# A change to a kernel

A Trainium2 kernel in raw Bass. Each change is traced through the code before it is run; then its result is given, and at the end why.

## The inputs

From the reference program:

~~~python
kernel_name = 'mk_flamingo_gated_d4_seqx_r8_027d01'
~~~

The reference program's inputs, by name, type and shape:

~~~text
x: float32 [32, 128, 128]
ctx_1024: float32 [32, 77, 128]
g_xattn: float32 [4]
g_ffn: float32 [4]
L0_xattn_Wq: float32 [128, 128]
L0_xattn_bq: float32 [128]
L0_xattn_Wk: float32 [128, 128]
L0_xattn_bk: float32 [128]
L0_xattn_Wv: float32 [128, 128]
L0_xattn_bv: float32 [128]
L0_xattn_Wo: float32 [128, 128]
L0_xattn_bo: float32 [128]
L0_ffn_router_w: float32 [8, 128]
L0_ffn_w1: float32 [8, 128, 512]
L0_ffn_w2: float32 [8, 512, 128]
L1_xattn_sim_alpha: float32 [1]
L1_xattn_sim_beta: float32 [1]
L1_ffn_router_w: float32 [8, 128]
L1_ffn_router_b: float32 [8]
L1_ffn_w1: float32 [8, 128, 512]
L1_ffn_b1: float32 [8, 512]
L1_ffn_w2: float32 [8, 512, 128]
L1_ffn_b2: float32 [8, 128]
L1_ffn_gamma: float32 [128]
L1_ffn_beta: float32 [128]
L2_xattn_Wq: float32 [128, 128]
L2_xattn_Wk: float32 [128, 128]
L2_xattn_Wv: float32 [128, 128]
L2_xattn_Wo: float32 [128, 128]
L2_ffn_m1: float32 [128, 64]
L2_ffn_m2: float32 [64, 8, 64]
L2_ffn_mb: float32 [8, 64]
L2_ffn_w1: float32 [128, 8, 64]
L2_ffn_w2: float32 [64, 8, 128]
L2_ffn_b2: float32 [128]
L3_xattn_gamma_media: float32 [128]
L3_xattn_beta_media: float32 [128]
L3_xattn_gamma_lat: float32 [128]
L3_xattn_beta_lat: float32 [128]
L3_xattn_Wq: float32 [128, 1024]
L3_xattn_bq: float32 [1024]
L3_xattn_Wkv: float32 [128, 2048]
L3_xattn_bkv: float32 [2048]
L3_xattn_Wo: float32 [1024, 128]
L3_xattn_bo: float32 [128]
L3_ffn_Wg: float32 [128, 8]
L3_ffn_Ws1: float32 [128, 256]
L3_ffn_Ws3: float32 [128, 256]
L3_ffn_Ws2: float32 [256, 128]
L3_ffn_We1: float32 [8, 128, 256]
L3_ffn_We3: float32 [8, 128, 256]
L3_ffn_We2: float32 [8, 256, 128]
~~~

## The kernel

This version passes the check below. Parts that the changes do not touch are left out, as marked.

~~~python
from contextlib import ExitStack
import concourse.bass as bass
from concourse import mybir
ALU = mybir.AluOpType
ACT = mybir.ActivationFunctionType
AX = mybir.AxisListType
F32 = mybir.dt.float32
BF16 = mybir.dt.bfloat16
F32R = mybir.dt.float32r
B = 32
S = 128
D = 128
KC = 77
HEADS = 16
DK = D // HEADS
HG = 4
NG = HEADS // HG
GB = 4
NGB = B // GB
GT = GB * S
E0, F0 = 8, 512
MX, MY, ML = 8, 64, 64
E3, F3 = 8, 256
H3 = 8
KV = KC + S
EPS = 1e-5
VPAD = D // HG + DK
DEPTH = 6
HALVES = 2
HBATCH = B // HALVES
TILE = 256
TILES = HBATCH * S * 2 // TILE + E0 - 1
SLOTS = TILES * TILE
PGROUPS = HBATCH // GB
SLOT_ROWS = 23
def wait(eng, sem, value):
    if isinstance(value, int) and value <= 0:
        return
    eng.wait_ge(sem, value)
def pipeline(eng, step, n=B):
    step(-1, 1, True, False, False)
    step(0, 0, True, True, False)
    step(1, 1, True, True, True)
    with eng.Fori(0, (n - 4) // 2) as i:
        step(i * 2 + 2, 0, True, True, True)
        step(i * 2 + 3, 1, True, True, True)
    step(n - 2, 0, True, True, True)
    step(n - 1, 1, False, True, True)
    step(n, 0, False, False, True)
def pipeline4(eng, step, n=B):
    for i in range(-1, 4):
        step(i, i % 2, True, i >= 0, i >= 1, i >= 2)
    with eng.Fori(0, (n - 6) // 2) as i:
        step(i * 2 + 4, 0, True, True, True, True)
        step(i * 2 + 5, 1, True, True, True, True)
    for i in range(n - 2, n + 2):
        step(i, i % 2, i < n - 1, i < n, i <= n, True)
class Memory:
    pass
def row_of(ap):
    return ap.partition_broadcast(128)
def column_of(ap):
    return ap.rearrange("(p a) -> p a", a=1)
def allocate(nc, ctx):
    def sb(name, shape, dtype=F32):
        return ctx.enter_context(nc.sbuf_tensor(name, shape, dtype))
    m = Memory()
    m.x = sb("x_residual", [S, B, D])
    m.ctx = sb("context_rows", [KC, B, D])
    m.ctx_t = sb("context_transposed", [D, B * KC])
    m.moments = sb("x_moments", [S, B, 6])
    m.mean2 = sb("x_mean_doubled", [S, B])
    m.halves = sb("x_halves_difference", [S, B])
    m.var = sb("x_variance", [S, B])
    m.sd = sb("x_deviation", [S, B])
    m.rstd = sb("x_rstd", [S, B])
    m.shift = sb("x_shift", [S, B])
    m.eps = sb("layernorm_eps", [128, 1])
    m.unused = sb("unused_outputs", [128, 32])
    m.unused_columns = iter(range(32))
    m.one = sb("one", [128, 1])
    m.ident = sb("identity", [128, 128])
    m.ident_bf = sb("identity_bf16", [128, 128], BF16)
    m.group_mask = sb("head_in_group_mask", [128, HG])
    m.gate = sb("tanh_gates", [128, 8])
    m.down = sb("descending_count", [128, 128])
    m.earlier = sb("earlier_rows", [128, 128], BF16)
    m.all_ones = sb("all_ones", [128, 128], BF16)
    m.continues = sb("same_expert_as_before", [128, E0 * HBATCH])
    m.ones8 = sb("ones_by_expert", [128, E0])
    m.tile_number = sb("tile_number", [1, TILES])
    m.scattered = {n: [ctx.enter_context(nc.semaphore(f"scattered_{h}_ffn{n}")) for h in range(HALVES)] for n in (0, 3)}
    m.gathered = {n: [ctx.enter_context(nc.semaphore(f"gathered_{k}_ffn{n}")) for k in range(4)] for n in (0, 3)}
    m.zeros = sb("zeros", [128, SLOT_ROWS, D])
    m.sorted_x = [nc.dram_tensor(f"sorted_x_{h}", (SLOTS, D), F32, kind="Internal").ap() for h in range(HALVES)]
    m.sorted_y = [nc.dram_tensor(f"sorted_y_{h}", (SLOTS, D), F32, kind="Internal").ap() for h in range(HALVES)]
    m.psum = ctx.enter_context(nc.psum_tensor("psum", [128, 8, 512], F32))
    m.wq0, m.wk0, m.wv0, m.wo0 = (sb(f"L0_w{c}", [D, D]) for c in "qkvo")
    m.wq2, m.wk2, m.wv2, m.wo2 = (sb(f"L2_w{c}_transposed", [D, D]) for c in "qkvo")
    m.w2_raw = sb("L2_weights_raw", [D, 4, D])
    m.bias_columns = sb("L0_bias_columns", [D, 3])
    m.row_bo0 = sb("L0_bo_row", [128, D])
    m.router_raw = sb("L0_router_raw", [E0, D])
    m.router_t = sb("L0_router_transposed", [D, E0])
    m.wg3 = sb("L3_router", [D, E3])
    m.alpha_beta = sb("L1_alpha_beta", [S, 2])
    m.up1, m.down1 = sb("L1_w_up", [D, F0]), sb("L1_w_down", [128, F0 // 128, D])
    m.b1_columns = sb("L1_b1_columns", [128, F0 // 128])
    m.row_b2, m.row_gamma, m.row_beta = (sb(f"L1_{n}_row", [S, D]) for n in ("b2", "gamma", "beta"))
    m.m1, m.m2 = sb("L2_m1", [D, ML]), sb("L2_m2_and_mb", [ML + 1, MX * MY])
    m.w1_2, m.w2_2 = sb("L2_w1", [D, MX * MY]), sb("L2_w2", [128, MX * MY // 128, D])
    m.row_b2_2 = sb("L2_b2_row", [S, D])
    m.wq3, m.wkv3, m.wo3 = sb("L3_wq", [D, H3 * D]), sb("L3_wkv", [D, 2, H3 * D]), sb("L3_wo", [D, H3, D])
    m.b_rows3 = sb("L3_bias_rows", [H3, 2, D])
    m.row_out3 = sb("L3_output_bias_row", [S, D])
    m.rows3 = sb("L3_norm_rows", [S, 4, D])
    m.c_moments = sb("context_moments", [KC, B, 6])
    return m
def later_loads(m, a):
    loads = [(m.alpha_beta[:, 0:1], row_of(a["L1_xattn_sim_alpha"])), (m.alpha_beta[:, 1:2], row_of(a["L1_xattn_sim_beta"])),
             (m.up1[:, :], a["L1_ffn_w1"][0]), (m.down1[:, :, :], a["L1_ffn_w2"][0].rearrange("(c f) d -> f c d", f=128))]
    loads += [(m.b1_columns[:, c:c + 1], column_of(a["L1_ffn_b1"][0, c * 128:(c + 1) * 128])) for c in range(F0 // 128)]
    loads += [(m.row_b2[:, :], row_of(a["L1_ffn_b2"][0])), (m.row_gamma[:, :], row_of(a["L1_ffn_gamma"])),
              (m.row_beta[:, :], row_of(a["L1_ffn_beta"]))]
    loads += [(m.m1[:, :], a["L2_ffn_m1"]), (m.m2[0:ML, :], a["L2_ffn_m2"].rearrange("l x y -> l (x y)")),
              (m.m2[ML:ML + 1, :], a["L2_ffn_mb"].rearrange("(o x) y -> o (x y)", o=1)),
              (m.w1_2[:, :], a["L2_ffn_w1"].rearrange("d x y -> d (x y)")), (m.row_b2_2[:, :], row_of(a["L2_ffn_b2"]))]
    w2_blocks = a["L2_ffn_w2"].rearrange("y (c i) d -> i y c d", i=2)
    loads += [(m.w2_2[i * MY:(i + 1) * MY, :, :], w2_blocks[i]) for i in range(2)]
    loads += [(m.wq3[:, :], a["L3_xattn_Wq"]), (m.wkv3[:, :, :], a["L3_xattn_Wkv"].rearrange("d (t n) -> d t n", t=2)),
              (m.wo3[:, :, :], a["L3_xattn_Wo"].rearrange("(h c) d -> c h d", c=D)),
              (m.b_rows3[:, 0, :], a["L3_xattn_bq"].rearrange("(h c) -> h c", c=D)),
              (m.b_rows3[:, 1, :], a["L3_xattn_bkv"][H3 * D:2 * H3 * D].rearrange("(h c) -> h c", c=D)),
              (m.row_out3[:, :], row_of(a["L3_xattn_bo"]))]
    loads += [(m.rows3[:, i, :], row_of(a[f"L3_xattn_{n}"])) for i, n in enumerate(("gamma_media", "beta_media", "gamma_lat", "beta_lat"))]
    return loads
def prepare(nc, ctx, m, a):
    def sem(name):
        return ctx.enter_context(nc.semaphore(name))
    ctx_loaded, small_loaded, w_loaded = (sem(n) for n in ("ctx_loaded", "small_loaded", "w_loaded"))
    blank, ident_ready, mask_ready, down_ready = (sem(n) for n in ("blank", "ident_ready", "mask_ready", "down_ready"))
    identb_ready, tanh_done = sem("identb_ready"), sem("tanh_done")
    tr_done, tr_read = sem("tr_done"), sem("tr_read")
    gated = sem("gated")
    zero_ready = sem("zero_ready")
    m.scratch_cleared = sem("scratch_cleared")
    m.later_loaded = sem("later_loaded")
    m.later_count = 16 * len(later_loads(m, a))
    NT = B // GB
    LOADS_X = 4
    x_loaded = [sem(f"x_loaded_{q}") for q in range(LOADS_X)]
    with nc.Block() as block:
        @block.sync
        def _(sync):
            for q in range(LOADS_X):
                rows = slice(q * B // LOADS_X, (q + 1) * B // LOADS_X)
                sync.dma_start(m.x[:, rows, :], a["x"][rows].rearrange("b s d -> s b d")).then_inc(x_loaded[q], 16)
            sync.dma_start(m.w2_raw[:, 0, :], a["L2_xattn_Wq"]).then_inc(w_loaded, 16)
            sync.dma_start(m.w2_raw[:, 1, :], a["L2_xattn_Wk"]).then_inc(w_loaded, 16)
            sync.dma_start(m.w2_raw[:, 2, :], a["L2_xattn_Wv"]).then_inc(w_loaded, 16)
            sync.dma_start(m.w2_raw[:, 3, :], a["L2_xattn_Wo"]).then_inc(w_loaded, 16)
            sync.dma_start(m.router_raw[:, :], a["L0_ffn_router_w"]).then_inc(w_loaded, 16)
            for to, of in later_loads(m, a):
                sync.dma_start(to, of).then_inc(m.later_loaded, 16)
            sync.wait_ge(zero_ready, 1)
            for half in range(HALVES):
                for q in range(SLOTS // (128 * SLOT_ROWS)):
                    rows = m.sorted_x[half][q * 128 * SLOT_ROWS:(q + 1) * 128 * SLOT_ROWS, :].rearrange("(p r) d -> p r d", p=128)
                    sync.dma_start(rows, m.zeros[:, :, :]).then_inc(m.scratch_cleared, 16)
            sync.wait_ge(small_loaded, 16 * 11)
# ... lines 171 to 197 left out
        def _(pool):
# ... lines 199 to 205 left out
            nc.gpsimd.memset(m.zeros[:, :, :], 0.0).then_inc(zero_ready, 1)
            nc.gpsimd.iota(m.tile_number[:, :], [[1, TILES]], base=0, channel_multiplier=0,
                           allow_small_or_imprecise_dtypes=True).then_inc(down_ready, 1)
            nc.gpsimd.iota(m.down[:, :], [[-1, 128]], base=128, channel_multiplier=0,
# ... lines 210 to 246 left out
def preload(nc, m, func):
    column = next(m.unused_columns)
    nc.scalar.activation(m.unused[:, column:column + 1], m.one[:, 0:1], func)
def variance_of_x(nc, m, dve, parts_ready, var_ready):
    even_mean, even_m2, odd_mean, odd_m2 = (m.moments[:, :, c] for c in (1, 2, 4, 5))
    nc.vector.tensor_tensor(m.mean2[:, :], even_mean, odd_mean, ALU.add).then_inc(parts_ready, 1)
    nc.vector.tensor_tensor(m.halves[:, :], even_mean, odd_mean, ALU.subtract).then_inc(parts_ready, 1)
    nc.vector.tensor_tensor(m.var[:, :], even_m2, odd_m2, ALU.add).then_inc(parts_ready, 1)
    dve.wait_ge(parts_ready, 3)
    nc.vector.scalar_tensor_tensor(m.halves[:, :], m.halves[:, :], 0.25, m.halves[:, :], ALU.mult, ALU.mult).then_inc(parts_ready, 1)
    dve.wait_ge(parts_ready, 4)
    nc.vector.scalar_tensor_tensor(m.var[:, :], m.var[:, :], 1.0 / D, m.halves[:, :], ALU.mult, ALU.add).then_inc(var_ready, 1)
def rstd_of_x(nc, m, dve, sd_ready, rstd_ready, shift_ready):
    dve.wait_ge(sd_ready, 1)
    nc.vector.reciprocal(m.rstd[:, :], m.sd[:, :]).then_inc(rstd_ready, 1)
    dve.wait_ge(rstd_ready, 1)
    nc.vector.scalar_tensor_tensor(m.shift[:, :], m.mean2[:, :], -0.5, m.rstd[:, :], ALU.mult, ALU.mult).then_inc(shift_ready, 1)
    dve.wait_ge(shift_ready, 1)
def head_attention(nc, m, sem, layer, w, clear):
# ... lines 266 to 275 left out
    with ExitStack() as ctx:
        def sb(name, shape, dtype=F32):
            return ctx.enter_context(nc.sbuf_tensor(f"{name}_{layer}", shape, dtype))
# ... lines 279 to 290 left out
        def scores_view():
            t = m.psum[:, 0:NG, 0:HG * KC]
            return t.rearrange("p j (h k) -> p k j h", k=KC) if over_heads else t.rearrange("p j (h k) -> p j h k", k=KC)
        def per_row(t, par):
            return t[:, par, :] if over_heads else t[:, par, :].rearrange("p (j h) -> p j h", h=HG)
# ... lines 296 to 321 left out
                def copy_group(b, g):
                    wait(act, s["pt_in_psum"], (b - 1) * NG + g + 1)
                    wait(act, s["ot_in_psum"], b - 1)
                    nc.scalar.copy(pt[:, g * HG:(g + 1) * HG, :],
                                   m.psum[0:KC, 4 + g % 2, :].rearrange("p (h s) -> p h s", s=S)).then_inc(pt_read[g], 1)
# ... lines 327 to 412 left out
                def transposes(b, nxt, g):
                    if g >= 2:
                        wait(pe, pt_read[g - 2], b)
                    else:
                        wait(pe, pt_read[g + 2], b - 1)
                    wait(pe, s["probs_ready"], (b - 1) * NG + g + 1)
                    for h in range(HG):
                        last = nc.tensor.transpose(m.psum[0:KC, 4 + g % 2, h * S:(h + 1) * S], e[:, nxt, g * HG + h, :], m.ident[:, :])
                    last.then_inc(s["pt_in_psum"], 1)
# ... lines 422 to 429 left out
                            last = nc.tensor.matmul(m.psum[:, j, 0:HG * KC], qt[rows, par, :],
                                                    ktm[rows, par, :, :].rearrange("p h k -> p (h k)"), start=True, stop=True)
                        last.then_inc(s["scores_done"], 1)
                    if front:
                        wait(pe, s["xn_ready"], b + 2)
                        wait(pe, s["q_ready"], b + 1)
                        wait(pe, s["k_ready"], b + 1)
                        wait(pe, s["v_ready"], b)
                        nc.tensor.transpose(m.psum[:, 6, 0:S], xn[:, nxt, :], m.ident[:, :]).then_inc(s["xt_in_psum"], 1)
                    if tail:
                        wait(pe, s["ot_ready"], b - 1)
                        nc.tensor.matmul(m.psum[:, 7, S:2 * S], ot[:, :], wo[:, :], start=True, stop=True).then_inc(s["y_done"], 1)
                    if back:
                        transposes(b, nxt, 0)
                        transposes(b, nxt, 1)
                    if middle:
                        wait(pe, s["negmax_ready"], b + 1)
                        for j in range(NG):
                            nm = negmax[:, par, :]
                            nm = nm.unsqueeze(1) if over_heads else nm[:, j * HG:(j + 1) * HG].unsqueeze(2)
                            last = nc.tensor.matmul(m.psum[:, j, 0:HG * KC].rearrange("p (h k) -> p h k", k=KC), m.ident_bf[:, :],
                                                    nm.to_broadcast([S, HG, KC]), start=False, stop=True, skip_group_check=True)
                        last.then_inc(s["shifted"], 1)
                    if front:
                        wait(pe, s["xt_ready"], b + 2)
                    if middle:
                        wait(pe, s["ct_ready"], b + 1)
                        if not front:
                            wait(pe, s["k_ready"], b + 1)
                            wait(pe, s["v_ready"], b)
                        nc.tensor.matmul(m.psum[0:KC, 6, 3 * S:4 * S], cts[:, par, :], wv[:, :], start=True, stop=True).then_inc(s["v_in_psum"], 1)
                    if front:
                        nc.tensor.matmul(m.psum[:, 6, S:2 * S], wq[:, :], xt[:, nxt, :], start=True, stop=True)
                        wait(pe, s["ct_ready"], b + 2)
                        nc.tensor.matmul(m.psum[:, 6, 2 * S:2 * S + KC], wk[:, :], cts[:, nxt, :], start=True, stop=True)\
                            .then_inc(s["proj_in_psum"], 1)
                    if back:
                        transposes(b, nxt, 2)
                        transposes(b, nxt, 3)
                        wait(pe, s["v_ready"], b)
                        wait(pe, s["x_done"], b - 1)
                        wait(pe, s["ot_ready"], b - 1)
                        for pair in ((0, 1), (2, 3)):
                            for g in pair:
                                wait(pe, pt_read[g], b)
                            for h in range(HG):
                                for g in pair:
                                    at = (g * HG + h) * VPAD - h * DK
                                    lhs = vpad[:, nxt, :, :].rearrange("p h c -> p (h c)")[:, at:at + 32]
                                    last = nc.tensor.matmul(m.psum[32 * g:32 * g + 32, 7, 0:S], lhs, pt[:, g * HG + h, :],
                                                            start=(h == 0), stop=(h == HG - 1), skip_group_check=True)
                        last.then_inc(s["ot_in_psum"], 1)
                pipeline4(pe, step)
def sparse_experts(nc, m, sem, layer, router_t, packed, shared_weights, clear, out=None):
    hidden = F0 if layer == 0 else F3
    chunks = hidden // 128
    sides = 1 if layer == 0 else 2
    shared = shared_weights is not None
    down_at = sides * hidden
    names = ("parts_ready var_ready sd_ready rstd_ready shift_ready xn_ready xt_in_psum xts_ready logits_in_psum "
             "exp_wanted exp_ready picked counted ranked tiles_known scale_ready "
             "tile_loaded_0 tile_loaded_1 tile_loaded_2 tile_loaded_3 tile_loaded_4 tile_loaded_5 sorted_t_in_psum sorted_t_ready hidden_in_psum silu_ready hidden_ready "
             "y_in_psum y_ready y_stored_0 y_stored_1 combined link "
             "shared_loaded shared_hidden shared_silu shared_hid_ready shared_y shared_added stored")
    s = {n: sem(f"{n}_ffn{layer}") for n in names.split()}
    scattered, gathered = m.scattered[layer], m.gathered[layer]
    tile_loaded = [s[f"tile_loaded_{k}"] for k in range(DEPTH)]
    y_stored = [s[f"y_stored_{k}"] for k in range(2)]
    gate = m.gate[:, 4 + layer:5 + layer]
    LOADS = 2
    NTILES = HALVES * TILES
    LAG = 4
    with ExitStack() as ctx:
        def sb(name, shape, dtype=F32):
            return ctx.enter_context(nc.sbuf_tensor(f"{name}_ffn{layer}", shape, dtype))
        xn = sb("xn", [S, B, D])
        xts = sb("xt", [D, B * S if shared else 2 * GT])
        probs = sb("probs", [S, HALVES, HBATCH, E0])
        work, rec = sb("work", [S, HBATCH]), sb("weight_recip", [S, HBATCH])
        top = sb("top_probs", [S, 2, HBATCH])
        pick = sb("pick", [S, 2, HBATCH, E0])
        either = sb("picked_either", [S, HALVES, HBATCH * E0], BF16)
        total = sb("batch_totals", [S, E0, HBATCH])
        upto = sb("running_totals", [S, E0, HBATCH])
        count_i = sb("expert_tiles_int", [S, E0], mybir.dt.int32)
        count = sb("expert_tiles", [S, E0])
        first = sb("expert_first_tile", [S, E0])
        last = sb("expert_tiles_upto", [S, E0])
        rank = sb("slot_by_expert", [S, E0, HBATCH])
        product = sb("slot_products", [S, HBATCH, E0])
        slot_f = sb("slot_float", [S, 2, HBATCH])
        slot = sb("slot", [S, HALVES, 2, HBATCH], mybir.dt.uint32)
        weight = sb("expert_weight", [S, HALVES, 2, HBATCH])
        work_row = sb("tile_experts_passed", [1, TILES])
        passed = sb("tile_passed", [1, TILES, E0])
        expert = sb("tile_expert", [1, HALVES, TILES], mybir.dt.int32)
        xs = sb("sorted_rows", [128, DEPTH, TILE // 128, D])
        w = sb("tile_weights", [128, DEPTH, down_at + chunks * D])
        xst = sb("sorted_transposed", [D, 2, TILE])
        silu = sb("silu", [128, 2, TILE]) if layer == 3 else None
        hid = sb("hidden", [128, 2, chunks, TILE])
        y = sb("expert_rows", [128, 2, TILE // 128, D])
        yg = sb("gathered_rows", [S, 4, 2, D])
        if shared:
            su, sd_ = sb("shared_w_up", [D, sides, hidden]), sb("shared_w_down", [128, chunks, D])
            ssilu = sb("shared_silu", [128, 2, GT])
            shid = sb("shared_hidden", [128, 2, chunks, GT])
            third = sb("gate_third", [S, 1])
        def routing(half, which):
            bank, at = 4 + half // (HALVES // 2), half % (HALVES // 2) * 256 + which * HBATCH * E0
            return m.psum[:, bank, at:at + HBATCH * E0]
        def counts_of(half, which):
            return routing(half, 1 + which)
        def logits_of(half):
            return routing(half, 0)
        with nc.Block() as block:
            @block.sync
            def _(sync):
                if shared:
                    ws1, ws3, ws2 = shared_weights
                    sync.dma_start(su[:, 0, :], ws1).then_inc(s["shared_loaded"], 16)
                    sync.dma_start(su[:, 1, :], ws3).then_inc(s["shared_loaded"], 16)
                    sync.dma_start(sd_[:, :, :], ws2.rearrange("(c f) d -> f c d", f=128)).then_inc(s["shared_loaded"], 16)
                def load(n):
                    k, half, j = n % DEPTH, n // TILES, n % TILES
                    if j == 0:
                        sync.wait_ge(s["tiles_known"], half + 1)
                    e = sync.value_load(expert[0:1, half, j:j + 1], min_val=0, max_val=E0 - 1)
                    if n >= DEPTH:
                        sync.wait_ge(s["y_in_psum"], n - DEPTH + 1)
                    sync.dma_start(w[:, k, :], packed[bass.ds(e, 1)].rearrange("o p c -> p (o c)")).then_inc(tile_loaded[k], 16)
                    if j == 0:
                        sync.wait_ge(scattered[half], 16 * 2 * HBATCH)
                    sync.dma_start(xs[:, k, :, :], m.sorted_x[half][j * TILE:(j + 1) * TILE, :].rearrange("(u p) d -> p u d", p=128))\
                        .then_inc(tile_loaded[k], 16)
                def keep(n):
                    sync.wait_ge(s["y_ready"], n + 1)
                    sync.dma_start(m.sorted_y[n // TILES][n % TILES * TILE:(n % TILES + 1) * TILE, :].rearrange("(u p) d -> p u d", p=128), y[:, n % 2, :, :])\
                        .then_inc(y_stored[n % 2], 16)
                for n in range(NTILES + DEPTH):
                    if n < NTILES:
                        load(n)
                    if n >= DEPTH:
                        keep(n - DEPTH)
                if out is not None:
                    for g in range(NGB):
                        sync.wait_ge(s["combined"], (g + 1) * GB)
                        rows = slice(g * GB, (g + 1) * GB)
                        sync.dma_start(out[rows].rearrange("b s d -> s b d"), m.x[:, rows, :]).then_inc(s["stored"], 16)
                    sync.wait_ge(s["stored"], 16 * NGB)
            @block.gpsimd
            def _(pool):
                clear(pool)
                pool.wait_ge(m.scratch_cleared, 16 * (HALVES * SLOTS // (128 * SLOT_ROWS)))
                for half in range(HALVES):
                    pool.wait_ge(s["ranked"], half + 1)
                    for b in range(HBATCH):
                        for k in range(2):
                            nc.gpsimd.indirect_dma_start(m.sorted_x[half][:, :], bass.IndirectOffsetOnAxis(slot[:, half, k, b:b + 1], 0),
                                                         xn[:, half * HBATCH + b, :], None).then_inc(scattered[half], 16)
                for half in range(HALVES):
                    done = (half + 1) * TILES
                    pool.wait_ge(y_stored[0], 16 * ((done + 1) // 2))
                    pool.wait_ge(y_stored[1], 16 * (done // 2))
                    for b in range(HBATCH):
                        n = half * HBATCH + b
                        if n >= 4:
                            pool.wait_ge(s["combined"], n - 3)
                        for k in range(2):
                            nc.gpsimd.indirect_dma_start(yg[:, n % 4, k, :], None, m.sorted_y[half][:, :],
                                                         bass.IndirectOffsetOnAxis(slot[:, half, k, b:b + 1], 0)).then_inc(gathered[n % 4], 16)
            @block.scalar
            def _(act):
                act.wait_ge(s["var_ready"], 1)
                nc.scalar.activation(m.sd[:, :], m.var[:, :], ACT.Sqrt, bias=m.eps[:, 0:1]).then_inc(s["sd_ready"], 1)
                preload(nc, m, ACT.Exp)
                def exponent(half):
                    act.wait_ge(s["exp_wanted"], half + 1)
                    nc.scalar.activation(probs[:, half, :, :], probs[:, half, :, :], ACT.Exp,
                                         scale=1.0 if layer == 0 else -1.0).then_inc(s["exp_ready"], 1)
                for g in range(NGB):
                    act.wait_ge(s["xt_in_psum"], g + 1)
                    if g >= 2 and not shared:
                        act.wait_ge(s["logits_in_psum"], g - 1)
                    at = g if shared else g % 2
                    nc.scalar.copy(xts[:, at * GT:(at + 1) * GT], m.psum[:, 6 + g % 2, :]).then_inc(s["xts_ready"], 1)
                    if g % PGROUPS == 0 and g > 0:
                        exponent(g // PGROUPS - 1)
                exponent(HALVES - 1)
                preload(nc, m, ACT.Gelu if layer == 0 else ACT.Silu)
                if shared:
                    for g in range(NGB):
                        for c in range(chunks):
                            act.wait_ge(s["shared_hidden"], g * chunks + c + 1)
                            if g * chunks + c >= 2:
                                act.wait_ge(s["shared_hid_ready"], g * chunks + c - 1)
                            nc.scalar.activation(ssilu[:, c, :], m.psum[:, c, :], ACT.Silu).then_inc(s["shared_silu"], 1)
                for n in range(NTILES):
                    par = n % 2
                    if layer == 0:
                        if n >= 2:
                            act.wait_ge(s["y_in_psum"], n - 1)
                        for half in range(2):
                            act.wait_ge(s["hidden_in_psum"], n * 2 + half + 1)
                            nc.scalar.activation(hid[:, par, 2 * half:2 * half + 2, :].rearrange("p c t -> p (c t)"), m.psum[:, 2 * par + half, :],
                                                 ACT.Gelu).then_inc(s["hidden_ready"], 1)
                    else:
                        act.wait_ge(s["hidden_in_psum"], n * 2 + 1)
                        if n >= 1:
                            act.wait_ge(s["hidden_ready"], n)
                        nc.scalar.activation(silu[:, :, :].rearrange("p c t -> p (c t)"), m.psum[:, 2 * par, :], ACT.Silu).then_inc(s["silu_ready"], 1)
                if out is None:
                    preload(nc, m, ACT.Sqrt)
            @block.vector
            def _(dve):
                variance_of_x(nc, m, dve, s["parts_ready"], s["var_ready"])
                if shared:
                    nc.vector.tensor_scalar(third[:, :], gate, 1.0 / 3.0, None, ALU.mult).then_inc(s["scale_ready"], 1)
                rstd_of_x(nc, m, dve, s["sd_ready"], s["rstd_ready"], s["shift_ready"])
                for g in range(NGB):
                    for t in range(GB):
                        at = g * GB + t
                        ins = nc.vector.tensor_scalar(xn[:, at, :], m.x[:, at, :], m.rstd[:, at:at + 1], m.shift[:, at:at + 1], ALU.mult, ALU.add)
                    ins.then_inc(s["xn_ready"], 1)
                wide = [S, HBATCH, E0]
                by_expert = [S, E0, HBATCH]
                count_links = [0]
                def link(ins):
                    count_links[0] += 1
                    ins.then_inc(s["link"], 1)
                    dve.wait_ge(s["link"], count_links[0])
                def spread(t):
                    return t.unsqueeze(2).to_broadcast(wide)
                down = m.down[:, 0:E0].unsqueeze(1).to_broadcast(wide)
                for half in range(HALVES):
                    p = probs[:, half, :, :]
                    raw = logits_of(half).rearrange("p (b e) -> p b e", e=E0)
                    dve.wait_ge(s["logits_in_psum"], (half + 1) * PGROUPS)
                    if layer == 0:
                        link(nc.vector.tensor_reduce(top[:, 0, :], raw, AX.X, ALU.max))
                        nc.vector.tensor_tensor(p, raw, spread(top[:, 0, :]), ALU.subtract).then_inc(s["exp_wanted"], 1)
                    else:
                        nc.vector.tensor_copy(p, raw).then_inc(s["exp_wanted"], 1)
                    dve.wait_ge(s["exp_ready"], half + 1)
                    if layer == 0:
                        link(nc.vector.tensor_reduce(work[:, :], p, AX.X, ALU.add))
                        link(nc.vector.reciprocal(rec[:, :], work[:, :]))
                        link(nc.vector.tensor_tensor(p, p, spread(rec[:, :]), ALU.mult))
                    else:
                        link(nc.vector.tensor_scalar(p, p, 1.0, None, ALU.add))
                        link(nc.vector.reciprocal(p, p))
                    for k in range(2):
                        pk = pick[:, k, :, :]
                        link(nc.vector.tensor_reduce(top[:, k, :], p, AX.X, ALU.max))
                        link(nc.vector.tensor_tensor(pk, p, spread(top[:, k, :]), ALU.is_ge))
                        link(nc.vector.tensor_tensor(pk, pk, down, ALU.mult))
                        link(nc.vector.tensor_reduce(work[:, :], pk, AX.X, ALU.max))
                        link(nc.vector.tensor_tensor(pk, pk, spread(work[:, :]), ALU.is_equal))
                        if k == 0:
                            link(nc.vector.scalar_tensor_tensor(p, pk, -4.0, p, ALU.mult, ALU.add))
                    nc.vector.tensor_tensor(either[:, half, :].rearrange("p (b e) -> p b e", e=E0), pick[:, 0, :, :], pick[:, 1, :, :], ALU.add)\
                        .then_inc(s["picked"], 1)
                    link(nc.vector.scalar_tensor_tensor(work[:, :], top[:, 0, :], 1e-9 if layer == 0 else 0.0, top[:, 1, :], ALU.add, ALU.add))
                    link(nc.vector.reciprocal(rec[:, :], work[:, :]))
                    link(nc.vector.tensor_scalar(rec[:, :], rec[:, :], gate, 1.0 if layer == 0 else 1.0 / 3.0, ALU.mult, ALU.mult))
                    link(nc.vector.tensor_tensor(weight[:, half, :, :], top[:, :, :], rec[:, :].unsqueeze(1).to_broadcast([S, 2, HBATCH]), ALU.mult))
                    dve.wait_ge(s["counted"], half + 1)
                    before = counts_of(half, 0).rearrange("p (b e) -> p e b", e=E0)
                    totals = counts_of(half, 1).rearrange("p (b e) -> p e b", e=E0)
                    link(nc.vector.tensor_copy(total[:, :, :], totals))
                    link(nc.vector.tensor_tensor_scan(upto[:, :, :].rearrange("p e b -> p (e b)"), m.continues[:, :],
                                                      total[:, :, :].rearrange("p e b -> p (e b)"), 0.0, ALU.mult, ALU.add))
                    link(nc.vector.tensor_scalar(count_i[:, :], upto[:, :, HBATCH - 1], float(TILE - 1), None, ALU.add))
                    link(nc.vector.tensor_scalar(count_i[:, :], count_i[:, :], TILE.bit_length() - 1, None, ALU.logical_shift_right))
                    link(nc.vector.tensor_copy(count[:, :], count_i[:, :]))
                    link(nc.vector.tensor_tensor_scan(last[:, :], m.ones8[:, :], count[:, :], 0.0, ALU.mult, ALU.add))
                    link(nc.vector.tensor_tensor(first[:, :], last[:, :], count[:, :], ALU.subtract))
                    link(nc.vector.tensor_tensor(upto[:, :, :], upto[:, :, :], total[:, :, :], ALU.subtract))
                    link(nc.vector.scalar_tensor_tensor(rank[:, :, :], first[:, :].unsqueeze(2).to_broadcast(by_expert), float(TILE), upto[:, :, :],
                                                        ALU.mult, ALU.add))
                    link(nc.vector.tensor_tensor(rank[:, :, :], rank[:, :, :], before, ALU.add))
                    for k in range(2):
                        link(nc.vector.tensor_tensor(product[:, :, :], rank[:, :, :].rearrange("p e b -> p b e"), pick[:, k, :, :], ALU.mult))
                        link(nc.vector.tensor_reduce(slot_f[:, k, :], product[:, :, :], AX.X, ALU.add))
                    nc.vector.tensor_copy(slot[:, half, :, :], slot_f[:, :, :]).then_inc(s["ranked"], 1)
                    link(nc.vector.tensor_tensor(passed[:, :, :], m.tile_number[:, :].unsqueeze(2).to_broadcast([1, TILES, E0]),
                                                 last[0:1, :].unsqueeze(1).to_broadcast([1, TILES, E0]), ALU.is_ge))
                    link(nc.vector.tensor_reduce(work_row[:, :], passed[:, :, :], AX.X, ALU.add))
                    nc.vector.tensor_scalar(expert[:, half, :], work_row[:, :], float(E0 - 1), None, ALU.min).then_inc(s["tiles_known"], 1)
                def combine(n):
                    half, b = n // HBATCH, n % HBATCH
                    dve.wait_ge(gathered[n % 4], 32 * (n // 4 + 1))
                    link(nc.vector.scalar_tensor_tensor(m.x[:, n, :], yg[:, n % 4, 0, :], weight[:, half, 0, b:b + 1], m.x[:, n, :], ALU.mult, ALU.add))
                    nc.vector.scalar_tensor_tensor(m.x[:, n, :], yg[:, n % 4, 1, :], weight[:, half, 1, b:b + 1], m.x[:, n, :], ALU.mult, ALU.add)\
                        .then_inc(s["combined"], 1)
                    if out is None:
                        dve.wait_ge(s["combined"], n + 1)
                        nc.vector.bn_stats(m.moments[:, n, :], m.x[:, n, :])
                if shared:
                    dve.wait_ge(s["scale_ready"], 1)
                    for g in range(NGB + 1):
                        if g < NGB:
                            for c in range(chunks):
                                dve.wait_ge(s["shared_silu"], g * chunks + c + 1)
                                if g >= 2:
                                    dve.wait_ge(s["shared_y"], g - 1)
                                nc.vector.tensor_tensor(shid[:, g % 2, c, :], ssilu[:, c, :], m.psum[:, 2 + c, :], ALU.mult).then_inc(s["shared_hid_ready"], 1)
                        if g >= 1:
                            dve.wait_ge(s["shared_y"], g)
                            xg = m.x[:, (g - 1) * GB:g * GB, :].rearrange("p b d -> p (b d)")
                            nc.vector.scalar_tensor_tensor(xg, m.psum[:, 4 + (g - 1) % 2, :], third[:, 0:1], xg, ALU.mult, ALU.add).then_inc(s["shared_added"], 1)
                    dve.wait_ge(s["shared_added"], NGB)
                def transposed(n):
                    dve.wait_ge(s["sorted_t_in_psum"], n + 1)
                    if n >= 2:
                        dve.wait_ge(s["hidden_in_psum"], (n - 1) * 2)
                    nc.vector.tensor_copy(xst[:, n % 2, :], m.psum[:, 6 + n % 2, 0:TILE]).then_inc(s["sorted_t_ready"], 1)
                def gated(n):
                    dve.wait_ge(s["hidden_in_psum"], n * 2 + 2)
                    dve.wait_ge(s["silu_ready"], n + 1)
                    if n >= 2:
                        dve.wait_ge(s["y_in_psum"], n - 1)
                    nc.vector.tensor_tensor(hid[:, n % 2, :, :].rearrange("p c t -> p (c t)"), silu[:, :, :].rearrange("p c t -> p (c t)"),
                                            m.psum[:, 2 * (n % 2) + 1, :], ALU.mult).then_inc(s["hidden_ready"], 1)
                transposed(0)
                if layer == 3:
                    gated(0)
                transposed(1)
                for n in range(NTILES):
                    if n + 1 < NTILES and layer == 3:
                        gated(n + 1)
                    if n + 2 < NTILES:
                        transposed(n + 2)
                    dve.wait_ge(s["y_in_psum"], n + 1)
                    if n >= 2:
                        dve.wait_ge(y_stored[n % 2], 16 * (n // 2))
                    nc.vector.tensor_copy(y[:, n % 2, :, :], m.psum[:, 4 + n % 2, 0:TILE].rearrange("p (u d) -> p u d", d=D)).then_inc(s["y_ready"], 1)
                    done, at = (n - LAG) // TILES, (n - LAG) % TILES
                    if done >= 1 and at < HBATCH:
                        combine((done - 1) * HBATCH + at)
                for n in range(B - HBATCH, B):
                    combine(n)
            @block.tensor
            def _(pe):
                def count_picks(half):
                    pe.wait_ge(s["picked"], half + 1)
                    nc.tensor.matmul(counts_of(half, 0), m.earlier[:, :], either[:, half, :], start=True, stop=True)
                    nc.tensor.matmul(counts_of(half, 1), m.all_ones[:, :], either[:, half, :], start=True, stop=True)\
                        .then_inc(s["counted"], 1)
# ... lines 779 to 794 left out
                if not shared:
                    count_picks(HALVES - 1)
                if shared:
                    pe.wait_ge(s["shared_loaded"], 48)
                    def shared_up(g):
                        for c in range(chunks):
                            if g >= 1:
                                pe.wait_ge(s["shared_hid_ready"], (g - 1) * chunks + c + 1)
                            for side in range(2):
                                mm = nc.tensor.matmul(m.psum[:, 2 * side + c, :], su[:, side, c * 128:(c + 1) * 128], xts[:, g * GT:(g + 1) * GT],
                                                      start=True, stop=True)
                            mm.then_inc(s["shared_hidden"], 1)
                    def shared_down(g):
                        pe.wait_ge(s["shared_hid_ready"], (g + 1) * chunks)
                        if g < 2:
                            pe.wait_ge(s["ranked"], (g + 1) * HALVES // 2)
                        else:
                            pe.wait_ge(s["shared_added"], g - 1)
                        for t in range(GB):
                            for c in range(chunks):
                                mm = nc.tensor.matmul(m.psum[:, 4 + g % 2, t * D:(t + 1) * D], shid[:, g % 2, c, t * S:(t + 1) * S], sd_[:, c, :],
                                                      start=(c == 0), stop=(c == chunks - 1))
                        mm.then_inc(s["shared_y"], 1)
                    shared_up(0)
                    count_picks(HALVES - 1)
                    for g in range(1, NGB):
                        shared_up(g)
                        shared_down(g - 1)
                    shared_down(NGB - 1)
                    pe.wait_ge(s["shared_added"], NGB)
                pe.wait_ge(s["ranked"], HALVES)
                def transposes(n):
                    pe.wait_ge(tile_loaded[n % DEPTH], 16 * LOADS * (n // DEPTH + 1))
                    if n >= 2:
                        pe.wait_ge(s["sorted_t_ready"], n - 1)
                    for u in range(TILE // 128):
                        mm = nc.tensor.transpose(m.psum[:, 6 + n % 2, u * 128:(u + 1) * 128], xs[:, n % DEPTH, u, :], m.ident[:, :])
                    mm.then_inc(s["sorted_t_in_psum"], 1)
                def up(n):
                    pe.wait_ge(s["sorted_t_ready"], n + 1)
                    if n >= 2:
                        pe.wait_ge(s["hidden_ready"], (n - 1) * (2 if layer == 0 else 1))
                    for half in range(2):
                        for c in range(2):
                            at = (2 * half + c) * 128
                            mm = nc.tensor.matmul(m.psum[:, 2 * (n % 2) + half, c * TILE:(c + 1) * TILE], w[:, n % DEPTH, at:at + 128], xst[:, n % 2, :], start=True, stop=True)
                        mm.then_inc(s["hidden_in_psum"], 1)
                def down(n):
                    pe.wait_ge(s["hidden_ready"], (n + 1) * (2 if layer == 0 else 1))
                    if n >= 2:
                        pe.wait_ge(s["y_ready"], n - 1)
                    for u in range(TILE // 128):
                        for c in range(chunks):
                            mm = nc.tensor.matmul(m.psum[:, 4 + n % 2, u * D:(u + 1) * D], hid[:, n % 2, c, u * 128:(u + 1) * 128],
                                                  w[:, n % DEPTH, down_at + c * D:down_at + (c + 1) * D], start=(c == 0), stop=(c == chunks - 1))
                    mm.then_inc(s["y_in_psum"], 1)
                transposes(0)
                up(0)
                transposes(1)
                for n in range(NTILES):
                    if n + 1 < NTILES:
                        up(n + 1)
                    if n + 2 < NTILES:
                        transposes(n + 2)
                    down(n)
def chain(eng, sem, done, length):
    count = [0]
    def link(ins):
        count[0] += 1
        assert count[0] <= length
        ins.then_inc(sem, 1)
        wait(eng, sem, done * length + count[0])
    return link
def competitive_attention(nc, m, sem, clear):
# ... lines 869 to 872 left out
    MID, BACK = 3, 4
    with ExitStack() as ctx:
        def sb(name, shape, dtype=F32):
            return ctx.enter_context(nc.sbuf_tensor(f"{name}_xattn1", shape, dtype))
# ... lines 877 to 894 left out
                def step(g, par, front, middle, back):
                    if middle:
                        wait(pool, s["best_ready"], g + 1)
                        wait(pool, s["agg_in_psum"], g - 1)
                        nc.gpsimd.tensor_tensor(weighted[:, par, :, 0:D], xn[:, par, :, :], best[:, par, :].unsqueeze(2).to_broadcast([S, GB, D]),
                                                ALU.mult).then_inc(s["weighted_ready"], 1)
                        wait(pool, s["x_moved"], g)
                        nc.gpsimd.tensor_tensor(gated[:, :], xn[:, par, :, :].rearrange("p b d -> p (b d)"), m.gate[:, 1:2].to_broadcast([S, GB * D]),
                                                ALU.mult).then_inc(s["xn_used"], 1)
                        wait(pool, s["xn_used"], g + 1)
                        xg = m.x[:, bass.ds(g * GB, GB), :].rearrange("p b d -> p (b d)")
                        nc.gpsimd.tensor_tensor(xg, xg, gated[:, :], ALU.add).then_inc(s["x_moved"], 1)
# ... lines 907 to 1028 left out
def dense_feed_forward(nc, m, sem, clear):
# ... lines 1030 to 1033 left out
    LINKS = 6
    with ExitStack() as ctx:
        def sb(name, shape, dtype=F32):
            return ctx.enter_context(nc.sbuf_tensor(f"{name}_ffn1", shape, dtype))
# ... lines 1038 to 1165 left out
def controller_feed_forward(nc, m, sem, clear):
# ... lines 1167 to 1171 left out
    HID = MX * MY
    CH = HID // 128
    with ExitStack() as ctx:
        def sb(name, shape, dtype=F32):
            return ctx.enter_context(nc.sbuf_tensor(f"{name}_ffn2", shape, dtype))
# ... lines 1177 to 1192 left out
                def step(b, par, front, middle, back, tail):
                    if front:
                        wait(pool, s["xn_ready"], b + 2)
                        nc.gpsimd.tensor_tensor(m.x[:, b + 1, :], m.x[:, b + 1, :], row_b2[:, :], ALU.add).then_inc(s["bias_added"], 1)
                    if middle:
                        wait(pool, s["ge_ready"], b + 1)
                        for half in range(2):
                            pv = pick[:, par, half * MX // 2:(half + 1) * MX // 2, :]
                            nc.gpsimd.tensor_tensor(pv, pv, m.down[:, 0:MY].unsqueeze(1).to_broadcast([S, MX // 2, MY]),
                                                    ALU.mult).then_inc(s["coded"], 1)
# ... lines 1203 to 1306 left out
def latent_attention(nc, m, sem, clear):
# ... lines 1308 to 1314 left out
    SCALE = D ** -0.5
    with ExitStack() as ctx:
        def sb(name, shape, dtype=F32):
            return ctx.enter_context(nc.sbuf_tensor(f"{name}_xattn3", shape, dtype))
# ... lines 1319 to 1337 left out
        HB = 2
        HH = 4
        Q_BANKS = (6, 4)
        PREP = 3 * H3 // 4 + 1
# ... lines 1342 to 1445 left out
                def normalize(b, slot):
                    wait(dve, s["kvt_in_psum"], b - 1)
                    wait(dve, s["kept"], (b - 1) * 2)
                    nc.vector.tensor_scalar(kn[0:KC, slot, 0, :], m.ctx[:, b, :], c_rstd[:, bass.ds(b, 1)],
                                            c_shift[:, bass.ds(b, 1)], ALU.mult, ALU.add).then_inc(s["cn_raw"], 1)
                    nc.vector.tensor_scalar(kn[:, slot, 1, :], m.x[:, b, :], l_scale[:, bass.ds(b, 1)],
                                            l_shift[:, bass.ds(b, 1)], ALU.mult, ALU.add).then_inc(s["ln_raw"], 1)
                def middle_one(b, par):
                    for half in range(2):
                        wait(dve, s["scores_done"], b * 2 + half + 1)
                        wait(dve, s["exp_ready"], b - 1)
                        banks, heads = slice(half * 2, half * 2 + 2), slice(half * HH, (half + 1) * HH)
                        sv = m.psum[:, banks, 0:HB * KV].rearrange("p n (h k) -> p n h k", h=HB)
                        nc.vector.tensor_reduce(negmax[:, par, heads].rearrange("p (n h) -> p n h", h=HB), sv, AX.X, ALU.max,
                                                negate=True).then_inc(s["negmax_ready"], 1)
                        wait(dve, s["negmax_ready"], b * 2 + half + 1)
                        nc.vector.tensor_scalar(shift_bias[:, par, heads], negmax[:, par, heads], SCALE, None, ALU.mult)\
                            .then_inc(s["shift_bias_ready"], 1)
# ... lines 1464 to 1574 left out
def store(nc, m, a, sem):
    stored = sem("stored")
    with nc.Block() as block:
        @block.sync
        def _(sync):
            sync.dma_start(a["out"].rearrange("b s d -> s b d"), m.x[:, :, :]).then_inc(stored, 16)
            sync.wait_ge(stored, 16)
def program(nc, a, last_phase=99, first_phase=0):
    with ExitStack() as ctx:
        m = allocate(nc, ctx)
        previous = []
        def phase(build, *args, **more):
            held = []
            def sem(name):
                held.append(nc.alloc_semaphore(name))
                return held[-1]
            def clear(pool):
                for old in previous:
                    pool.sem_clear(old)
            build(nc, m, sem, *args, clear, **more)
            for old in previous:
                nc.release_semaphore(old)
            previous[:] = held
# ... lines 1598 to 1614 left out
        if last_phase < 8:
            store(nc, m, a, lambda n: ctx.enter_context(nc.semaphore(n)))
_OUTS = [((B, S, D), "float32")]
def kernel(**inputs):
# ... lines 1619 to 1624 left out
    def packed(*parts):
        wide = [_np.asarray(p) if p.shape[1] == 128 else _np.asarray(p).reshape(p.shape[0], -1, 128, p.shape[2]).transpose(0, 2, 1, 3).reshape(p.shape[0], 128, -1)
                for p in parts]
        return _np.concatenate(wide, axis=2)
# ... lines 1629 to 1631 left out
    for name in inputs:
        v = _np.ascontiguousarray(inputs[name])
        arrays[f"in_{name}_dram"] = v
        args[name] = nc.dram_tensor(f"in_{name}_dram", v.shape, _mybir.dt.from_np(v.dtype), kind="ExternalInput").ap()
    for i, (shape, dtype) in enumerate(_OUTS):
        args["out"] = nc.dram_tensor(f"out_{i}_dram", shape, _mybir.dt.from_np(_np.dtype(dtype)), kind="ExternalOutput").ap()
# ... lines 1638 to 1641 left out
~~~

## The check

Each version is built for the chip and then run in the instruction-level simulator with its race detector on. The run must end, and the outputs must be finite and agree with the reference within bounds. A version can fail by a data race, a semaphore race, a deadlock, NaN or inf, wrong values, a read of memory that it has not written, or a refusal by the build. The simulator fills memory that was never written with NaN and refuses most reads of bytes that still belong to an earlier tile.

## Change 1, to the kernel above

~~~diff
--- before.py
+++ after.py
@@ -26,13 +26,13 @@
 EPS = 1e-5
 VPAD = D // HG + DK
 DEPTH = 6
-HALVES = 2
+HALVES = 4
 HBATCH = B // HALVES
 TILE = 256
 TILES = HBATCH * S * 2 // TILE + E0 - 1
 SLOTS = TILES * TILE
 PGROUPS = HBATCH // GB
-SLOT_ROWS = 23
+SLOT_ROWS = 15
 def wait(eng, sem, value):
     if isinstance(value, int) and value <= 0:
         return
~~~

### Trace

1. Hunk 1 sets `HALVES` from 2 to 4. HBATCH goes 16→8, TILES 23→15, SLOTS 5888→3840 and PGROUPS 4→2. This touches the `scattered` semaphores, `sorted_x`/`sorted_y`, `continues`, `tile_number`, the routing regions in PSUM banks 4 and 5, and all half and tile loops. The same hunk sets `SLOT_ROWS` from 23 to 15, which touches `m.zeros` and the clearing DMAs.

2. Is the scratch fully cleared? 128*15 = 1920 and 3840/1920 = 2, so there are two DMAs per half and eight in all. The Pool wait is `16 * (HALVES * SLOTS // (128 * SLOT_ROWS))` = 128, which equals eight times 16. All 3840 rows are covered.

3. Are 15 tiles enough? A half has 8*128*2 = 2048 rows. The sum of the rounded-up tile counts over 8 experts is at most 8+7 = 15, so the largest slot is below 3840. `expert` is capped at 7 by `ALU.min`. Shapes [1,4,15] and [S,4,2,8] match their indices.

4. Space: `zeros` falls from 11776 to 7680 bytes per partition. The `probs`, `slot` and `weight` totals are unchanged, and the per-half temporaries sized by `HBATCH` halve. `scattered` adds four semaphores. DRAM gets four smaller pairs under distinct names.

5. Routing in PSUM. With `half // (HALVES // 2)`, halves 0 and 1 use bank 4, and halves 2 and 3 use bank 5. Offsets are 0 or 256, plus `which * 64`. Half 0 spans 0..191 and half 1 spans 256..447, so they are disjoint and within 512 columns. `count_picks` uses `start=True, stop=True`. By the Trainium skill's PSUM page a start clears bits and not data, so the neighbour's finished sums survive.

6. Can PE write half 1's logits into bank 4 while VectorE reads half 0's? The skill's PSUM page makes two engines in one bank and quadrant a collision even at different columns. VectorE reads `raw` after `logits_in_psum` reaches 2. Group 2's logits need its `xts_ready`, and ScalarE gives that before `exponent(0)`, so this chain does not order them. `count_picks(0)` waits on `picked`, after both raw reads, and would order them if it, or another wait, stands before those logits. Those matmuls and the early `count_picks` calls are in lines 779 to 794, which are left out. This stays open.

7. Later bank uses. `count_picks(3)` waits for `picked` 4, which VectorE issues after it has finished half 2's reads of bank 5. `shared_down(0)` waits for `ranked` = 1*4//2 = 2, so both halves of bank 4 are done. `shared_down(1)` waits for 4, which covers bank 5. These expressions and the 256 offset fit four halves exactly.

8. ScalarE exponents. At g = 2, 4 and 6, halves 0, 1 and 2 run, and `exponent(HALVES - 1)` runs half 3. `exp_wanted` and `exp_ready` count to 4. VectorE cannot start half 1 before `counted` 1, so PE must issue `count_picks(0)` without needing group 5's copy. Its place is in the omitted loop, so no cycle is shown.

9. Tile ring, NTILES = 60. Tile 15 maps to half 1, j 0, and load waits for `tiles_known` 2 and `scattered[1]` = 256, which is 16 DMAs of 16. At n = 59, slot 5 waits for `tile_loaded` 32*10. Tile 54 waits for `y_in_psum` 49. Slot reuse does not depend on the odd half length.

10. Stores before the gather: done = 15 gives waits of 128 on `y_stored[0]` (tiles 0,2..14) and 112 on `y_stored[1]` (1,3..13). Could tile 16's increments stand in for tile 14's? VectorE copies y for tile 16 only after `y_stored[0]` reaches 16*8, and `keep(16)` waits for `y_ready` 17. That closes it. Done = 60 gives 480 on each.

11. Combines: n = 19..26 take batches 0..7, n = 34..41 take 8..15, and n = 49..56 take 16..23. The tail `range(B - HBATCH, B)` takes 24..31. Does `combine(0)` at n = 19 block its own source? It needs `keep(14)`, which follows `load(20)`. That needs `y_in_psum` 15, already reached, and `y_ready` 20 is already issued. All four scatters precede the gathers on Pool. No cycle.

12. `m.continues` is [128, 64], and its filling is left out in `prepare`. `tile_number` is filled with TILES entries in a printed line.

13. Weighing: every printed count and bound agrees for four halves. The riskiest access is logits into a bank whose other half VectorE reads. A PSUM bank conflict is the leading alternative, and its ordering rests on the omitted PE loop. The printed `ranked` wait by `HALVES // 2` and the two-per-bank layout are already written for this split, so a pass is the likelier forecast, with limited confidence.

Verdict before the run: it passes the check (chance of passing: 62 in 100).

### Result

The version failed with a data race.

~~~text
PsumBankConflict: PSUM bank conflict (core 0): PE WRITE(psum) and the earlier DVE READ(psum) both use PSUM bank 4, partitions 0-31, and nothing orders them: the earlier instruction is DVE instruction #343 and engine PE is only synchronized with DVE instructions through #321.
Prior Instruction I-3430 : DVE TensorTensor wait:S[link_ffn0]>=1 out=[dt.float32@probs_ffn0_set:[[256, 128], [1, 64]]] in=[dt.float32@psum_set+2048:[[4096, 128], [1, 64]], dt.float32@top_probs_ffn0_set:[[16, 128], [1, 8], [0, 8]]] op=AluOpType.subtract  update:S[exp_wanted_ffn0]++1
Current Instruction I-4312 :  PE Matmult wait:S[xts_ready_ffn0]>=3 out=[dt.float32@psum_set+2304:[[4096, 128], [1, 8]]] in=[dt.float32@L0_router_transposed_set:[[8, 128], [1, 8]], dt.float32@xt_ffn0_set:[[1024, 128], [1, 128]]] start_tensor_calc=True stop_tensor_calc=True tile_size=(128, 128) tile_position=(0, 0) 
~~~

## Trying a fix

Step 6 found this fault. `psum_set+2304` is bank 4, column 256: half 1's first logits, written by PE after `xts_ready_ffn0` 3. `psum_set+2048` is half 0's `raw`, read by DVE #343, while PE knows DVE only through #321. A bank for each half removes the sharing.

~~~diff
--- before.py
+++ after.py
@@ -537,5 +537,5 @@
             third = sb("gate_third", [S, 1])
         def routing(half, which):
-            bank, at = 4 + half // (HALVES // 2), half % (HALVES // 2) * 256 + which * HBATCH * E0
+            bank, at = 6 - HALVES + half, which * HBATCH * E0
             return m.psum[:, bank, at:at + HBATCH * E0]
         def counts_of(half, which):
@@ -808,5 +808,5 @@
                         pe.wait_ge(s["shared_hid_ready"], (g + 1) * chunks)
                         if g < 2:
-                            pe.wait_ge(s["ranked"], (g + 1) * HALVES // 2)
+                            pe.wait_ge(s["ranked"], HALVES - 1 + g)
                         else:
                             pe.wait_ge(s["shared_added"], g - 1)
@@ -816,4 +816,5 @@
                                                       start=(c == 0), stop=(c == chunks - 1))
                         mm.then_inc(s["shared_y"], 1)
+                    pe.wait_ge(s["ranked"], HALVES - 2)
                     shared_up(0)
                     count_picks(HALVES - 1)
~~~

Halves 0 to 3 now use banks 2 to 5, 192 columns each, so logits and counts never enter a bank whose other half VectorE reads. Banks 0 to 3 are next written by `shared_up(0)`, now behind `ranked` 2, or by `up(0)` behind `ranked` 4. `shared_down` waits for 3 and 4. The new wait could deadlock only if `count_picks(1)` is not issued in the omitted loop, which is unlikely since only the last call is printed after it. Chance of passing: 82 in 100.

The patched version passed the check.

The pass confirms that the patch, which gives each half its own bank, cures the fault and keeps four halves; the patched version was not run on a chip. The wait added before `shared_up(0)` adds no order. `count_picks(2)` must stand in the left-out lines, since VectorE waits for `counted` 3 and only `count_picks(HALVES - 1)` is printed after them. It waits for `picked` 3, which VectorE gives after `ranked` 2. "`up(0)` behind `ranked` 4" covers banks 0 and 1 only; `up(1)` writes 2 and 3. The `shared_down` hunk, not tested alone, adds nothing either: `shared_up(1)` first waits for `shared_hid_ready`, which VectorE gives only after `ranked` 4. The try left the place of `count_picks(1)` as likely; by the same argument, from `counted` 2, it must also stand in the left-out lines.

## Why change 1 failed

The Trainium skill's PSUM page makes bank × quadrant the unit that two engines must not share at once, so different columns give no protection. Before the change, two halves used banks 4 and 5, one each, and half 1's logits needed no wait on half 0's reads. On a chip the same page gives `PSUM_COLLISION` and wrong reads if the two overlap in time, so a run can be harmed (not run).

The trace in hindsight. Step 6 had the pair, the bank, the rule and the failed order through `xts_ready`, then left it open. Step 13 let the layout outweigh it: "already written for this split". That was assumed. `half // (HALVES // 2)` is general arithmetic, and it shows only that addresses fit, which is also all that step 7's "fit four halves exactly" can show about the logits.

The printed code pointed the other way: ScalarE calls `exponent` only after the copy of the next half's first group, which lets PE run ahead of VectorE. The waits step 7 lists, `picked` and `ranked`, guard later count matmuls and `shared_down`, not these logits. Step 5's disjoint columns and surviving sums are right, but they do not bear on a collision. The patched version gives each half its own bank again. The routing then also uses banks 2 and 3, so `shared_up(0)` must come after the reads of halves 0 and 1; the wait for `picked` 3 in `count_picks(2)` already gives that order. The counts of tiles, stores and combines in steps 9 to 11 hold on recount.

To carry over. When a count such as HALVES changes and feeds a PSUM bank index, list which halves now share a bank and quadrant, and for each TensorE write into it name the wait that orders it after VectorE's reads of the other half, or those reads after it; disjoint columns do not replace that wait.
